# A change to a kernel

A Trainium2 kernel in raw Bass. Each change is traced through the code before it is run; then its result is given, and at the end why.

## The inputs

From the reference program:

~~~python
kernel_name = 'mk_xattn_ffn_d2_seqx_r2_98ad44'
~~~

The reference program's inputs, by name, type and shape:

~~~text
x: float32 [4, 1024, 512]
ctx_1024: float32 [4, 64, 512]
mask_BxS2_bf1: bool [4, 64]
L0_ffn_rhs: float32 [512, 512]
L1_xattn_Wq: float32 [512, 1024]
L1_xattn_Wk: float32 [512, 1024]
L1_xattn_Wv: float32 [512, 1024]
L1_xattn_Wo: float32 [1024, 512]
L1_xattn_inv_temp: float32 [16]
L1_ffn_router_w: float32 [2, 8, 512]
L1_ffn_router_b: float32 [2, 8]
L1_ffn_expert_w: float32 [2, 8, 512, 512]
L1_ffn_expert_b: float32 [2, 8, 512]
~~~

## The kernel

This version passes the check below. Parts that the changes do not touch are left out, as marked.

~~~python
import concourse.bass as bass
from concourse import mybir
from contextlib import ExitStack
P = 128
BATCH, SEQ, D = 4, 1024, 512
KV = 64
HEADS, DH = 16, 64
TOPK = 32
EXPERTS, LAYERS, CHOICES = 8, 2, 2
TOKENS = BATCH * SEQ
TILES = TOKENS // P
TPB = SEQ // P
DC = D // P
PAIRS = HEADS // 2
G = 2
GROUPS = TILES // G
GPB = GROUPS // BATCH
SLOTS = (CHOICES * TOKENS + EXPERTS * (P - 1)) // P
# ... lines 19 to 24 left out
TAKEN = -3.4e38
# ... lines 26 to 33 left out
AX = mybir.AxisListType
HELD = {}
def wait_for(eng, sem, count):
    eng.wait_ge(sem, count)
    if not isinstance(count, int):
        eng.sem_inc(HELD["waited"], 1)
def free_slot(eng, released, t, depth, per=1):
    if not isinstance(t, int) or t >= depth:
        wait_for(eng, released, (t - depth + 1) * per)
def pipeline(eng, count, stages, slots=2):
    first = min(lag for lag, _ in stages)
    last = max(lag for lag, _ in stages) + count
    cuts = {first, last}
    for lag, _ in stages:
        cuts |= {lag, lag + slots, lag + count}
    cuts = sorted(cuts)
    def window(w, place, live):
        for lag, stage in live:
            stage(w - lag, (place - lag) % slots)
    for a, b in zip(cuts, cuts[1:]):
        live = [(lag, stage) for lag, stage in stages if lag <= a < lag + count]
        looped = (b - a) // slots * slots if all(a - lag >= slots for lag, _ in live) else 0
        if looped >= 2 * slots:
            with eng.Fori(0, looped // slots) as body:
                for n in range(slots):
                    window(body * slots + (a + n), a + n, live)
            a += looped
        for w in range(a, b):
            window(w, w, live)
def build(nc, x, ctxT, ctx, mask, rhs, WqT, Wk, Wv, Wo, inv_temp, rwT, rb, ewT, eb, out):
    top = ExitStack()
    with top:
# ... lines 66 to 73 left out
            def sb(name, shape, dt=fp32):
                return stack.enter_context(nc.sbuf_tensor(name, shape, dt))
            def ps(name, shape, dt=fp32):
                return stack.enter_context(nc.psum_tensor(name, shape, dt))
            def sem(name):
                if not recycle:
                    return stack.enter_context(nc.semaphore(name))
                used.append(nc.alloc_semaphore(name))
                return used[-1]
            return stack, sb, ps, sem
        keep, sb, ps, sem = scope()
        top.enter_context(keep)
        X = sb("X", [P, TILES, D])
# ... lines 87 to 89 left out
        maskrow = sb("maskrow", [1, BATCH, HEADS // 2, KV], bf16)
# ... lines 91 to 96 left out
        with attention:
            KT = asb("KT", [P, PAIRS, BATCH * KV])
            VT = asb("VT", [P, PAIRS, BATCH * KV])
            kv_prep(nc, scope, KT, VT, ctxT, Wk, Wv, inv_temp)
            phase_a(nc, scope, X, x, ctxT, ctx, ident, mhalf)
            phase_b(nc, scope, X, rhs, identb, mhalf)
            phase_c(nc, scope, X, KT, VT, WqT, Wo, ident, mhalf, maskrow, onesrow)
        routing, rsb, _, _ = scope()
        with routing:
            R = Routing(rsb)
            W = rsb("expert_W", [P, EXPERTS, DC, D])
            for layer in range(LAYERS):
                route(nc, scope, R, layer, X, W, ident, mhalf, rwT, rb, ewT, hidden, made)
                experts(nc, scope, R, layer, W, ident, eb, hidden, made)
            combine(nc, scope, R, X, made, out)
def constants(nc, scope, ident, identb, mhalf, onesrow, maskrow, mask):
    stack, sb, ps, sem = scope()
    with stack:
        m8 = sb("m8", [1, BATCH, KV], u8)
# ... lines 116 to 134 left out
        def _(dve):
            dve.wait_ge(mask_in, 16)
            for n in range(HEADS // 2):
                dve.tensor_scalar(maskrow[0:1, :, n, :], m8[0:1, :, :], 1.0, -MASKED, ALU.subtract, ALU.mult)
def kv_prep(nc, scope, KT, VT, ctxT, Wk, Wv, inv_temp):
    stack, sb, ps, sem = scope()
    with stack:
        cT = sb("cT", [P, DC, BATCH * KV])
        wk = sb("wk", [P, DC, HEADS * DH])
        wv = sb("wv", [P, DC, HEADS * DH])
# ... lines 145 to 165 left out
        def _(pe):
# ... lines 167 to 169 left out
            for p in range(PAIRS):
                for w, acc, done, released in ((wk, pk, k_mm, k_out), (wv, pv, v_mm, v_out)):
                    free_slot(pe, released, p, 2)
                    for k in range(DC):
                        mm = pe.matmul(acc[:, p % 2, 0:BATCH * KV], w[:, k, p * P:(p + 1) * P], cT[:, k, :],
# ... lines 175 to 177 left out
        def _(act):
            act.wait_ge(it_done, 1)
            for p in range(PAIRS):
                act.wait_ge(k_mm, p + 1)
                act.activation(KT[:, p, :], pk[:, p % 2, 0:BATCH * KV], ACT.Identity,
                               scale=it8[:, p:p + 1]).then_inc(k_out, 1)
        @block.vector
        def _(dve):
            dve.wait_ge(it_in, 16)
            dve.tensor_scalar(it8[:, :], it[:, :], DH ** -0.5, None, ALU.mult).then_inc(it_done, 1)
            for p in range(PAIRS):
                dve.wait_ge(v_mm, p + 1)
                dve.tensor_copy(VT[:, p, :], pv[:, p % 2, 0:BATCH * KV]).then_inc(v_out, 1)
def rstd_steps(pool, rstd, nmr, mv, mhalf, chain, base, done):
    pool.tensor_scalar(rstd, mv[:, :, 1], LN_EPS, None, ALU.add).then_inc(chain, 1)
    pool.tensor_scalar(nmr, mv[:, :, 0], -1.0, None, ALU.mult).then_inc(chain, 1)
# ... lines 194 to 196 left out
    pool.tensor_tensor(nmr, nmr, rstd, ALU.mult).then_inc(done, 1)
def phase_a(nc, scope, X, x, ctxT, ctx, ident, mhalf):
    stack, sb, ps, sem = scope()
    with stack:
        DEEP = 4
        cT = sb("a_cT", [P, DC, BATCH * KV])
        cn = sb("a_cn", [KV, BATCH, D])
# ... lines 204 to 209 left out
        nmax = sb("a_nmax", [P, DEEP, G])
        probs = sb("a_probs", [P, DEEP, G, KV])
        Z = sb("a_Z", [P, DEEP, G])
        rZ = sb("a_rZ", [P, DEEP, G])
        pT = sb("a_pT", [KV, DEEP, G, P])
        psT = ps("a_psT", [P, G, DC, P])
        psS = ps("a_psS", [P, 2, 512])
# ... lines 217 to 228 left out
        nmax_done = sem("a_nmax_done")
# ... lines 230 to 237 left out
        S = psS[:, :, 0:G * KV].rearrange("p n (g s) -> p n g s", g=G)
        PT = psP[0:KV, :, 0:G * P].rearrange("p n (g s) -> p n g s", g=G)
        @block.sync
        def _(sp):
            sp.dma_start(cT[:, :, :], ctxT.rearrange("(k p) n -> p k n", p=P)).then_inc(c_in, 16)
            sp.dma_start(cn[:, :, :], ctx.rearrange("(b s) d -> s b d", b=BATCH)).then_inc(c_in, 16)
            def load(i, s):
                if not isinstance(i, int) or i >= DEEP:
                    wait_for(sp, x_in[s], (i // DEEP) * 16)
                sp.dma_start(X[:, bass.ds(i * G, G), :], xv[:, bass.ds(i * G, G), :]).then_inc(x_in[s], 16)
            pipeline(sp, GROUPS, [(0, load)], DEEP)
        @block.vector
        def _(dve):
            def stats(i, s):
                wait_for(dve, x_in[s], (i // DEEP + 1) * 16)
                free_slot(dve, rstd_done, i, DEEP)
                for g in range(G):
                    last = dve.bn_stats(bn[:, s, g, :], X[:, i * G + g, :])
# ... lines 256 to 260 left out
            def row_max(i, s):
                wait_for(dve, s_mm, i + 1)
                free_slot(dve, p_done, i, DEEP)
                dve.tensor_reduce(nmax[:, s, :], S[:, s % 2, :, :], AX.X, ALU.max, negate=True).then_inc(nmax_done, 1)
# ... lines 265 to 268 left out
            def residual(i, s):
                wait_for(dve, o_mm, i + 1)
                wait_for(dve, rZ_done, i + 1)
                for g in range(G):
                    xt = X[:, i * G + g, :]
                    last = dve.scalar_tensor_tensor(xt, psO[:, g, :], rZ[:, s, g:g + 1], xt, ALU.mult, ALU.add)
                last.then_inc(x_done, 1)
            pipeline(dve, GROUPS, [(4, row_max), (0, stats), (5, inverse), (6, residual)], DEEP)
        @block.gpsimd
        def _(pool):
            def rstds(i, s):
# ... lines 280 to 283 left out
            pipeline(pool, GROUPS, [(0, rstds)], DEEP)
        @block.scalar
        def _(act):
            def norm(i, s):
                wait_for(act, rstd_done, i + 1)
                free_slot(act, yT_mm, i, 2)
                for g in range(G):
                    last = act.activation(y[:, s % 2, g, :], X[:, i * G + g, :], ACT.Identity,
                                          bias=nmr[:, s, g:g + 1], scale=rstd[:, s, g:g + 1])
                last.then_inc(y_done, 1)
            def copy_yT(i, s):
                wait_for(act, yT_mm, i + 1)
                free_slot(act, s_mm, i, 2)
                act.activation(yT[:, s % 2, :, :, :], psT[:, :, :, :], ACT.Copy).then_inc(yT_done, 1)
            def exps(i, s):
                wait_for(act, nmax_done, i + 1)
                free_slot(act, pT_mm, i, DEEP)
                free_slot(act, rZ_done, i, DEEP)
                for g in range(G):
                    last = act.activation(probs[:, s, g, :], S[:, s % 2, g, :], ACT.Exp, bias=nmax[:, s, g:g + 1],
                                          accum_out=Z[:, s, g:g + 1])
                last.then_inc(p_done, 1)
            def copy_pT(i, s):
                wait_for(act, pT_mm, i + 1)
                free_slot(act, o_mm, i, DEEP)
                act.activation(pT[:, s, :, :], PT[:, s % 2, :, :], ACT.Copy).then_inc(pT_done, 1)
            pipeline(act, GROUPS, [(1, norm), (2, copy_yT), (4, exps), (5, copy_pT)], DEEP)
        @block.tensor
        def _(pe):
# ... lines 313 to 320 left out
            def scores(i, s):
                wait_for(pe, yT_done, i + 1)
                free_slot(pe, p_done, i, 2)
                for g in range(G):
                    for k in range(DC):
                        mm = pe.matmul(S[:, s % 2, g, :], yT[:, s % 2, g, k, :],
                                       cT[:, k, bass.ds((i // GPB) * KV, KV)], start=(k == 0), stop=(k == DC - 1))
# ... lines 328 to 340 left out
            pipeline(pe, GROUPS, [(2, transpose_y), (5, transpose_p), (6, values), (3, scores)], DEEP)
def phase_b(nc, scope, X, rhs, identb, mhalf):
    stack, sb, ps, sem = scope()
    with stack:
        DEEP = 4
# ... lines 346 to 357 left out
        scale = sb("b_scale", [P, 2 * DEEP, G])
# ... lines 359 to 388 left out
        def _(dve):
            dve.memset(minus_round[:, :], -ROUND).then_inc(w_chain, 1)
            dve.wait_ge(w_in, 16)
            dve.tensor_reduce(wabs[:, 0, :], w[:, :, :].rearrange("p k n -> p n k"), AX.X, ALU.max,
                              apply_absolute_value=True).then_inc(w_chain, 1)
            dve.wait_ge(wmax_done, 1)
            dve.tensor_scalar(wscale[:, :], wmax[:, :], 1e-12, 1.0 / INT8_MAX, ALU.max, ALU.mult).then_inc(w_chain, 1)
# ... lines 396 to 398 left out
            for k in range(DC):
                dve.tensor_tensor(w[:, k, :], w[:, k, :], winv[:, :], ALU.mult).then_inc(w_chain, 1)
# ... lines 401 to 406 left out
            def stats(i, s):
                free_slot(dve, rstd_done, i, DEEP)
                for g in range(G):
                    last = dve.bn_stats(bn[:, s, g, :], X[:, i * G + g, :])
# ... lines 411 to 415 left out
            def quantize(i, s):
                wait_for(dve, y_done, i + 1)
                dve.tensor_reduce(amax[:, s, :], y[:, s, :, :], AX.X, ALU.max,
                                  apply_absolute_value=True).then_inc(sc_chain, 1)
                wait_for(dve, sc_chain, i * 4 + 1)
                dve.tensor_scalar(scale[:, i % (2 * DEEP), :], amax[:, s, :], 1e-12, 1.0 / INT8_MAX, ALU.max,
                                  ALU.mult).then_inc(sc_chain, 1)
                wait_for(dve, sc_chain, i * 4 + 2)
                dve.reciprocal(inv[:, s, :], scale[:, i % (2 * DEEP), :]).then_inc(sc_chain, 1)
                wait_for(dve, sc_chain, i * 4 + 3)
                for g in range(G):
                    yt = y[:, s, g, :]
                    last = dve.tensor_scalar(yt, yt, inv[:, s, g:g + 1], INT8_MAX, ALU.mult, ALU.min)
                last.then_inc(sc_chain, 1)
                wait_for(dve, sc_chain, i * 4 + 4)
                dve.tensor_scalar(y[:, s, :, :], y[:, s, :, :], -INT8_MAX, ROUND, ALU.max,
                                  ALU.add).then_inc(v_done, 1)
            def rescale(i, s):
                wait_for(dve, o_mm, i + 1)
                free_slot(dve, x_done, i, 2)
                for g in range(G):
# ... lines 437 to 443 stand in the diff
            pool.partition_all_reduce(wmax[:, :], wabs[:, 0, :], P, bass.bass_isa.ReduceOp.max).then_inc(wmax_done, 1)
            def rstds(i, s):
                wait_for(pool, mv_done, i + 1)
                free_slot(pool, y_done, i, DEEP)
                rstd_steps(pool, rstd[:, s, :], nmr[:, s, :], mv[:, s, :, :], mhalf[:, 0:G],
                           chain, i * 3, rstd_done)
            def residual(i, s):
# ... lines 451 to 457 stand in the diff
                wait_for(act, rstd_done, i + 1)
                free_slot(act, q_done, i, DEEP)
                for g in range(G):
                    last = act.activation(y[:, s, g, :], X[:, i * G + g, :], ACT.Identity,
                                          bias=nmr[:, s, g:g + 1], scale=rstd[:, s, g:g + 1])
                last.then_inc(y_done, 1)
            def unround(i, s):
                wait_for(act, v_done, i + 1)
                free_slot(act, qT_mm, i, 2)
                act.activation(q[:, s % 2, :, :], y[:, s, :, :], ACT.Identity,
                               bias=minus_round[:, :]).then_inc(q_done, 1)
            def copy_qT(i, s):
                wait_for(act, qT_mm, i + 1)
                free_slot(act, o_mm, i, 2)
                act.activation(qT[:, s % 2, :, :, :], psT[:, s % 2, :, :, :], ACT.Copy).then_inc(qT_done, 1)
            act.wait_ge(w_chain, 1)
            pipeline(act, GROUPS, [(1, norm), (4, copy_qT), (3, unround)], DEEP)
        @block.tensor
        def _(pe):
# ... lines 477 to 481 left out
                    for k in range(DC):
                        mm = pe.transpose(psT[:, s % 2, g, k, :], q[:, s % 2, g, k * P:(k + 1) * P], identb[:, :])
                mm.then_inc(qT_mm, 1)
            def product(i, s):
                wait_for(pe, qT_done, i + 1)
                free_slot(pe, d_done, i, 2)
                for g in range(G):
                    for k in range(DC):
                        mm = pe.matmul(psO[:, s % 2, g, :], qT[:, s % 2, g, k, :], wq[:, k, :],
                                       start=(k == 0), stop=(k == DC - 1))
                mm.then_inc(o_mm, 1)
            pipeline(pe, GROUPS, [(4, transpose_q), (4, product)], DEEP)
# ... lines 494 to 499 stand in the diff
        KB = sb("c_KB", [P, 2, P])
        VB = sb("c_VB", [P, 2, P])
        wo = sb("c_wo", [P, 2, D])
        bn = sb("c_bn", [P, 2, 1, 6])
        mv = sb("c_mv", [P, 2, 1, 2])
        rstd = sb("c_rstd", [P, 2, 1])
        nmr = sb("c_nmr", [P, 2, 1])
# ... lines 507 to 515 stand in the diff
        den = sb("c_den", [P, HEADS])
        rden = sb("c_rden", [P, HEADS])
        aT = sb("c_aT", [P, PAIRS, P])
        psY = ps("c_psY", [P, DC, P])
        psS = ps("c_psS", [P, HEADS, KV])
        psA = ps("c_psA", [P, PAIRS, P])
        psO = ps("c_psO", [P, D])
        psM = ps("c_psM", [P, DC, P])
        psU = ps("c_psU", [P, D])
        wq_in = sem("c_wq_in")
        wo_in = sem("c_wo_in")
        blocks_zero = sem("c_blocks_zero")
        kb_done = sem("c_kb_done")
        vb_done = sem("c_vb_done")
        m_mm = sem("c_m_mm")
        m_done = sem("c_m_done")
        u_mm = sem("c_u_mm")
        u_done = sem("c_u_done")
        bn_done = sem("c_bn_done")
        mv_done = sem("c_mv_done")
        chain = sem("c_chain")
        rstd_done = sem("c_rstd_done")
        y_done = sem("c_y_done")
        yT_mm = sem("c_yT_mm")
# ... lines 540 to 547 stand in the diff
        den_done = sem("c_den_done")
        rden_done = sem("c_rden_done")
        a_done = sem("c_a_done")
        aT_mm = sem("c_aT_mm")
        aT_done = sem("c_aT_done")
        o_mm = sem("c_o_mm")
# ... lines 554 to 561 stand in the diff
            def load_wq(u, s):
                free_slot(sp, m_mm, u, 2)
                sp.dma_start(wq[:, s, :], WqT[bass.ds((u % PAIRS) * P, P), :]).then_inc(wq_in, 16)
                wait_for(sp, wq_in, (u + 1) * 16)
            def load_wo(u, s):
                free_slot(sp, u_mm, u, 2)
                sp.dma_start(wo[:, s, :], Wo[bass.ds((u % PAIRS) * P, P), :]).then_inc(wo_in, 16)
                wait_for(sp, wo_in, (u + 1) * 16)
            pipeline(sp, PREPS, [(-8, load_wq), (-5, load_wo)])
        @block.vector
        def _(dve):
            def stats(t, s):
                free_slot(dve, rstd_done, t, 2)
                dve.bn_stats(bn[:, s, 0, :], X[:, t, :]).then_inc(bn_done, 1)
                wait_for(dve, bn_done, t + 1)
                dve.bn_aggr(mv[:, s, 0, :], bn[:, s, 0, :]).then_inc(mv_done, 1)
            def residual(t, s):
# ... lines 579 to 615 stand in the diff
            def rstds(t, s):
                wait_for(pool, mv_done, t + 1)
# ... lines 618 to 627 stand in the diff
                pool.tensor_scalar(den[:, :], Z[:, :], NORM_EPS, None, ALU.mult).then_inc(den_chain, 1)
                wait_for(pool, den_chain, t + 1)
                pool.tensor_tensor(den[:, :], den[:, :], kept[:, :], ALU.add).then_inc(den_done, 1)
            def normalize(t, s):
                wait_for(pool, rden_done, t + 1)
                e = E[:, s, :, :]
# ... lines 634 to 640 stand in the diff
                wait_for(act, rstd_done, t + 1)
                free_slot(act, yT_mm, t, 1)
                act.activation(y[:, :], X[:, t, :], ACT.Identity, bias=nmr[:, s, :],
                               scale=rstd[:, s, :]).then_inc(y_done, 1)
            def copy_yT(t, s):
                wait_for(act, yT_mm, t + 1)
                free_slot(act, s_mm, t, 2)
                act.activation(yT[:, s, :, :], psY[:, :, :], ACT.Copy).then_inc(yT_done, 1)
            def copy_M(u, s):
                wait_for(act, m_mm, u + 1)
                act.activation(M[:, (u // PAIRS) % 2, :, bass.ds((u % PAIRS) * P, P)], psM[:, :, :],
                               ACT.Copy).then_inc(m_done, 1)
            def copy_U(u, s):
# ... lines 654 to 660 stand in the diff
                    last = act.activation(E[:, s, h, :], S[:, s, h, :], ACT.Exp, bias=nmax[:, h:h + 1],
                                          accum_out=Z[:, h:h + 1])
                last.then_inc(e_done, 1)
            def copy_aT(t, s):
                wait_for(act, aT_mm, t + 1)
                free_slot(act, o_mm, t, 1)
                act.activation(aT[:, :, :], psA[:, :, :], ACT.Copy).then_inc(aT_done, 1)
# ... lines 668 to 673 stand in the diff
                for h in range(2):
                    at = slice(h * DH, (h + 1) * DH)
                    last = act.activation(B[at, s, at], T[at, u % PAIRS, bass.ds((u // PAIRS) * KV, KV)],
                                          ACT.Copy)
                last.then_inc(done, 1)
            def spread_K(u, s):
                spread(u, s, KT, KB, m_mm, kb_done)
            def spread_V(u, s):
                spread(u, s, VT, VB, u_mm, vb_done)
            act.wait_ge(blocks_zero, 2)
            pipeline(act, TILES, [(5, copy_aT), (-8, spread_K), (-5, spread_V), (1, norm), (3, exps), (2, copy_S),
                                  (1, copy_yT), (-7, copy_M), (-4, copy_U)])
        @block.tensor
        def _(pe):
            def scores(t, s):
# ... lines 689 to 691 left out
                for n in range(2):
                    half = psS[:, n * HALF:(n + 1) * HALF, :]
# ... lines 694 to 717 left out
            def transpose_a(t, s):
                wait_for(pe, a_done, t + 1)
                free_slot(pe, aT_done, t, 1)
                a = E[:, s, :, :].rearrange("p h s -> p (h s)")
# ... lines 722 to 732 left out
            pipeline(pe, TILES, [(5, transpose_a), (2, scores), (5, values), (1, transpose_y), (-7, make_M),
                                 (-4, make_U)])
class Routing:
    def __init__(self, sb):
# ... lines 737 to 739 left out
        self.eid = sb("r_eid", [P, EXPERTS])
        self.follows = sb("r_follows", [P, EXPERTS, TILES])
        self.token = sb("r_token", [P, TILES])
        self.lane = sb("r_lane", [P, P], fp16)
        self.first = sb("r_first", [P, SLOTS], fp16)
        self.pos = sb("r_pos", [P, TILES, CHOICES], u32)
        self.tokens = sb("r_tokens", [P, SLOTS], u32)
        self.expert_of = sb("r_expert_of", [1, SLOTS], i32)
def gather_rows(pool, done, R, t, s, idx, picked, rows, made):
    pool.tensor_copy(idx[:, s, :, :], R.pos[:, bass.ds(t * G, G), :]).then_inc(picked, 1)
    wait_for(pool, picked, t + 1)
    for g in range(G):
        for c in range(CHOICES):
            pool.indirect_dma_start(rows[:, s, g, c, :], None, made,
                                    bass.IndirectOffsetOnAxis(ap=idx[:, s, g, c:c + 1], axis=0)).then_inc(done[s], 16)
def route(nc, scope, R, layer, X, W, ident, mhalf, rwT, rb, ewT, hidden, made):
    stack, sb, ps, sem = scope(recycle=True)
    with stack:
        L = f"r{layer}_"
        DEEP = 4
        PICKS = TILES * CHOICES
        CHUNK = 8
        CHUNKS = PICKS // CHUNK
        rw = sb(L + "rw", [P, DC, EXPERTS])
        rbr = sb(L + "rbr", [1, EXPERTS])
        rows = sb(L + "rows", [P, DEEP, G, CHOICES, D])
        h = rows[:, :, :, 0, :]
        hT = sb(L + "hT", [P, 2, G, DC, P])
        logits = sb(L + "logits", [P, TILES, EXPERTS])
        best = sb(L + "best", [P, TILES, 8])
        which = sb(L + "which", [P, TILES, 8], u32)
        whichf = sb(L + "whichf", [P, TILES, CHOICES])
        hot = sb(L + "hot", [P, TILES, CHOICES, EXPERTS])
        chosen = sb(L + "chosen", [P, TILES, EXPERTS], bf16)
        perm = sb(L + "perm", [P, EXPERTS, TILES])
        upto = sb(L + "upto", [P, EXPERTS, TILES])
        row = sb(L + "row", [P, TILES, EXPERTS])
        n_pad = sb(L + "n_pad", [P, EXPERTS], i32)
        n_cut = sb(L + "n_cut", [P, EXPERTS], i32)
        filled = sb(L + "filled", [P, EXPERTS])
        one = sb(L + "one", [P, EXPERTS])
        ends = sb(L + "ends", [P, EXPERTS])
        starts = sb(L + "starts", [P, EXPERTS])
        past = sb(L + "past", [1, SLOTS, EXPERTS])
        npast = sb(L + "npast", [1, SLOTS])
        rowf = sb(L + "rowf", [P, PICKS])
        lane_i = sb(L + "lane_i", [P, PICKS], u32)
        lane_f = sb(L + "lane_f", [P, PICKS])
        tile_f = sb(L + "tile_f", [P, PICKS])
        lane_hot = sb(L + "lane_hot", [P, 2, CHUNK, P], fp16)
        slot_tok = sb(L + "slot_tok", [P, 2, CHUNK, SLOTS], fp16)
        psT = ps(L + "psT", [P, 2, G, DC, P])
        psL = ps(L + "psL", [P, 512])
        psR = ps(L + "psR", [P, 512])
        psN = ps(L + "psN", [P, 512])
# ... lines 795 to 801 stand in the diff
        hT_done = sem(L + "hT_done")
        l_mm = sem(L + "l_mm")
        top = sem(L + "top")
# ... lines 805 to 810 stand in the diff
        RW = psR[:, 0:TILES * EXPERTS].rearrange("p (t e) -> p t e", t=TILES)
        NT = psN[:, 0:TILES * EXPERTS].rearrange("p (t e) -> p t e", t=TILES)
        if layer == 0:
            bn = sb(L + "bn", [P, DEEP, G, 6])
            mv = sb(L + "mv", [P, DEEP, G, 2])
            rstd = sb(L + "rstd", [P, DEEP, G])
            nmr = sb(L + "nmr", [P, DEEP, G])
            bn_done = sem(L + "bn_done")
            mv_done = sem(L + "mv_done")
            chain = sem(L + "rstd_chain")
            rstd_done = sem(L + "rstd_done")
        else:
            idx = sb(L + "idx", [P, DEEP, G, CHOICES], u32)
            picked = sem(L + "picked")
            rows_in = [sem(L + f"rows_in{n}") for n in range(DEEP)]
        block = stack.enter_context(nc.Block())
        hv = hidden.rearrange("(t p) d -> p t d", p=P)
        def free_rows(eng, i, s):
            free_slot(eng, hT_mm, i, DEEP)
            if not isinstance(i, int) or i >= DEEP:
                wait_for(eng, h_out[s], (i // DEEP) * 16)
        @block.sync
        def _(sp):
            sp.dma_start(rw[:, :, :], rwT[layer].rearrange("(k p) e -> p k e", p=P)).then_inc(w_in, 16)
            sp.dma_start(rbr[:, :], rb[layer:layer + 1, :]).then_inc(w_in, 16)
# ... lines 836 to 848 stand in the diff
                free_slot(dve, rstd_done, i, DEEP)
                for g in range(G):
                    last = dve.bn_stats(bn[:, s, g, :], X[:, i * G + g, :])
                last.then_inc(bn_done, 1)
                wait_for(dve, bn_done, i + 1)
                for g in range(G):
                    last = dve.bn_aggr(mv[:, s, g, :], bn[:, s, g, :])
                last.then_inc(mv_done, 1)
            def add_outputs(i, s):
                wait_for(dve, rows_in[s], (i // DEEP + 1) * (G * CHOICES * 16))
                dve.tensor_tensor(h[:, s, :, :], rows[:, s, :, 0, :], rows[:, s, :, 1, :], ALU.add).then_inc(h_done, 1)
            def spread(values, shape, axis):
                return values.unsqueeze(axis).to_broadcast(shape)
            dve.memset(one[:, :], 1.0).then_inc(c, 1)
            pipeline(dve, GROUPS, [(0, stats if layer == 0 else add_outputs)], DEEP)
            dve.wait_ge(l_mm, GROUPS)
            dve.tensor_copy(logits[:, :, :], LG).then_inc(top, 1)
            dve.wait_ge(top, 1)
            for t in range(TILES):
                last = dve.max(best[:, t, :], logits[:, t, :])
            last.then_inc(top, 1)
            dve.wait_ge(top, 2)
            for t in range(TILES):
                last = dve.max_index(which[:, t, :], best[:, t, :], logits[:, t, :])
            last.then_inc(top, 1)
            dve.wait_ge(top, 3)
            dve.tensor_copy(whichf[:, :, :], which[:, :, 0:CHOICES]).then_inc(top, 1)
            dve.wait_ge(top, 4)
            shape = [P, PICKS, EXPERTS]
            dve.tensor_tensor(hot[:, :, :, :].rearrange("p t c e -> p (t c) e"), spread(R.eid[:, :], shape, 1),
                              spread(whichf[:, :, :].rearrange("p t c -> p (t c)"), shape, 2),
                              ALU.is_equal).then_inc(top, 1)
            dve.wait_ge(top, 5)
# ... lines 882 to 885 left out
            dve.tensor_tensor_scan(upto[:, :, :].rearrange("p e t -> p (e t)"),
                                   R.follows[:, :, :].rearrange("p e t -> p (e t)"),
                                   perm[:, :, :].rearrange("p e t -> p (e t)"), 0.0, ALU.mult, ALU.add).then_inc(c, 1)
            dve.wait_ge(c, 3)
            dve.tensor_scalar(n_pad[:, :], upto[:, :, TILES - 1], float(P - 1), None, ALU.add).then_inc(c, 1)
            dve.tensor_tensor(perm[:, :, :], upto[:, :, :], perm[:, :, :], ALU.subtract).then_inc(c, 1)
# ... lines 892 to 896 left out
            dve.tensor_tensor_scan(ends[:, :], one[:, :], filled[:, :], 0.0, ALU.mult, ALU.add).then_inc(c, 1)
            dve.wait_ge(c, 8)
            dve.tensor_tensor(starts[:, :], ends[:, :], filled[:, :], ALU.subtract).then_inc(c, 1)
            shape = [1, SLOTS, EXPERTS]
            dve.tensor_tensor(past[:, :, :], spread(ends[0:1, :], shape, 1), spread(R.first[0:1, :], shape, 2),
                              ALU.is_le).then_inc(c, 1)
            dve.wait_ge(c, 9)
            dve.tensor_tensor(perm[:, :, :], perm[:, :, :], spread(starts[:, :], [P, EXPERTS, TILES], 2),
                              ALU.add).then_inc(c, 1)
            dve.wait_ge(c, 11)
            dve.tensor_tensor(row[:, :, :], RW, perm[:, :, :].rearrange("p e t -> p t e"), ALU.add).then_inc(c, 1)
            dve.wait_ge(c, 12)
            for n in range(CHOICES):
                dve.tensor_tensor(hot[:, :, n, :], hot[:, :, n, :], row[:, :, :], ALU.mult).then_inc(c, 1)
            dve.wait_ge(c, 12 + CHOICES)
            dve.tensor_reduce(rowf[:, :], hot[:, :, :, :].rearrange("p t c e -> p (t c) e"), AX.X, ALU.add).then_inc(c, 1)
            dve.wait_ge(c, 13 + CHOICES)
            dve.tensor_copy(R.pos[:, :, :].rearrange("p t c -> p (t c)"), rowf[:, :]).then_inc(c, 1)
            dve.wait_ge(c, 14 + CHOICES)
# ... lines 916 to 935 stand in the diff
        @block.gpsimd
        def _(pool):
            if layer == 0:
                pool.memset(R.ones[:, :], 1.0).then_inc(made_const, 1)
                pool.memset(R.ones1[:, :], 1.0)
                pool.memset(R.follows[:, :, :], 1.0).then_inc(made_const, 1)
                for out, step, size, base, lane in ((R.eid, 1, EXPERTS, 0, 0), (R.token, P, TILES, -TOKEN_ZERO, 1),
                                                    (R.lane, 1, P, 0, 0), (R.first, P, SLOTS, 0, 0)):
                    pool.iota(out[:, :], [[step, size]], base=base, channel_multiplier=lane,
                              allow_small_or_imprecise_dtypes=True).then_inc(made_const, 1)
                pool.wait_ge(made_const, 6)
                pool.affine_select(out=R.tri[:, :], in_=R.ones[:, :], compare_op=ALU.is_gt, fill=0.0, base=0,
                                   pattern=[[1, P]], channel_multiplier=-1).then_inc(made_const, 1)
                pool.memset(R.follows[:, :, 0:1], 0.0).then_inc(made_const, 1)
            def rstds(i, s):
                wait_for(pool, mv_done, i + 1)
                free_slot(pool, h_done, i, DEEP)
                rstd_steps(pool, rstd[:, s, :], nmr[:, s, :], mv[:, s, :, :], mhalf[:, 0:G], chain, i * 3, rstd_done)
            def fetch(i, s):
# ... lines 955 to 960 stand in the diff
                wait_for(act, rstd_done, i + 1)
                free_rows(act, i, s)
                for g in range(G):
                    last = act.activation(h[:, s, g, :], X[:, i * G + g, :], ACT.Identity,
                                          bias=nmr[:, s, g:g + 1], scale=rstd[:, s, g:g + 1])
                last.then_inc(h_done, 1)
            def copy_hT(i, s):
                wait_for(act, hT_mm, i + 1)
                free_slot(act, l_mm, i, 2)
                act.activation(hT[:, s % 2, :, :, :], psT[:, s % 2, :, :, :], ACT.Copy).then_inc(hT_done, 1)
            pipeline(act, GROUPS, [(1, norm), (2, copy_hT)] if layer == 0 else [(0, copy_hT)], DEEP)
        @block.tensor
        def _(pe):
            pe.wait_ge(w_in, 32)
            if layer == 0:
# ... lines 976 to 982 left out
                mm.then_inc(hT_mm, 1)
            def logit(i, s):
                wait_for(pe, hT_done, i + 1)
                for g in range(G):
                    at = psL[:, bass.ds((i * G + g) * EXPERTS, EXPERTS)]
                    pe.matmul(at, R.ones1[:, :], rbr[:, :], start=True, stop=False)
                    for k in range(DC):
                        mm = pe.matmul(at, hT[:, s % 2, g, k, :], rw[:, k, :], start=False, stop=(k == DC - 1))
                mm.then_inc(l_mm, 1)
            pipeline(pe, GROUPS, [(0, transpose_h), (1, logit)], DEEP)
            pe.wait_ge(chosen_done, 1)
            marks = chosen[:, :, :].rearrange("p t e -> p (t e)")
            pe.matmul(psR[:, 0:TILES * EXPERTS], R.tri[:, :], marks, start=True, stop=True)
# ... lines 996 to 1001 stand in the diff
                mm.then_inc(i_mm, 1)
def experts(nc, scope, R, layer, W, ident, eb, hidden, made):
    stack, sb, ps, sem = scope(recycle=True)
    with stack:
        L = f"e{layer}_"
        DEEP = 4
        bias = sb(L + "bias", [P, EXPERTS, D])
        idx = sb(L + "idx", [P, DEEP], u32)
        rows = sb(L + "rows", [P, DEEP, D])
        rT = sb(L + "rT", [P, 2, DC, P])
        y = sb(L + "y", [P, DEEP, D])
        psT = ps(L + "psT", [P, 2, DC, P])
        psO = ps(L + "psO", [P, 2, D])
# ... lines 1015 to 1024 left out
        def _(sp):
            sp.dma_start(bias[:, :, :], eb[layer:layer + 1, :, :].to_broadcast([P, EXPERTS, D])).then_inc(bias_in, 16)
            slot = made.rearrange("(t p) d -> t p d", p=P)
            def store(t, s):
                wait_for(sp, y_done, t + 1)
                sp.dma_start(slot[bass.ds(t, 1), :, :].rearrange("o p d -> (o p) d"), y[:, s, :]).then_inc(y_out[s], 16)
            pipeline(sp, SLOTS, [(0, store)], DEEP)
# ... lines 1032 to 1034 left out
        def _(dve):
            dve.wait_ge(bias_in, 16)
            def add_bias(t, s):
                e = dve.value_load(R.expert_of[0:1, bass.ds(t, 1)], min_val=0, max_val=EXPERTS - 1)
                wait_for(dve, o_mm, t + 1)
                if not isinstance(t, int) or t >= DEEP:
                    wait_for(dve, y_out[s], (t // DEEP) * 16)
                dve.tensor_tensor(y[:, s, :], psO[:, s % 2, :], bias[:, bass.ds(e, 1), :].rearrange("p o d -> p (o d)"),
                                  ALU.add).then_inc(y_done, 1)
            pipeline(dve, SLOTS, [(0, add_bias)], DEEP)
        @block.gpsimd
        def _(pool):
            def fetch(t, s):
                free_slot(pool, rT_mm, t, DEEP)
                pool.tensor_copy(idx[:, s:s + 1], R.tokens[:, bass.ds(t, 1)]).then_inc(picked, 1)
                wait_for(pool, picked, t + 1)
                pool.indirect_dma_start(rows[:, s, :], None, hidden,
                                        bass.IndirectOffsetOnAxis(ap=idx[:, s:s + 1], axis=0)).then_inc(rows_in[s], 16)
            pipeline(pool, SLOTS, [(0, fetch)], DEEP)
        @block.scalar
        def _(act):
            def copy_rT(t, s):
                wait_for(act, rT_mm, t + 1)
                free_slot(act, o_mm, t, 2)
                act.activation(rT[:, s % 2, :, :], psT[:, s % 2, :, :], ACT.Copy).then_inc(rT_done, 1)
            pipeline(act, SLOTS, [(0, copy_rT)], DEEP)
        @block.tensor
        def _(pe):
# ... lines 1063 to 1068 left out
            def product(t, s):
                e = pe.value_load(R.expert_of[0:1, bass.ds(t, 1)], min_val=0, max_val=EXPERTS - 1)
                wait_for(pe, rT_done, t + 1)
                free_slot(pe, y_done, t, 2)
                for k in range(DC):
                    mm = pe.matmul(psO[:, s % 2, :], rT[:, s % 2, k, :],
                                   W[:, bass.ds(e, 1), k, :].rearrange("p o d -> p (o d)"),
                                   start=(k == 0), stop=(k == DC - 1))
                mm.then_inc(o_mm, 1)
            pipeline(pe, SLOTS, [(0, transpose_rows), (1, product)], DEEP)
def combine(nc, scope, R, X, made, out):
    stack, sb, ps, sem = scope()
    with stack:
        DEEP = 4
        idx = sb("o_idx", [P, DEEP, G, CHOICES], u32)
        rows = sb("o_rows", [P, DEEP, G, CHOICES, D])
# ... lines 1085 to 1092 left out
        def _(pool):
            def fetch(i, s):
                if not isinstance(i, int) or i >= DEEP:
                    wait_for(pool, y_out[s], (i // DEEP) * 16)
                gather_rows(pool, rows_in, R, i, s, idx, picked, rows, made)
            pipeline(pool, GROUPS, [(0, fetch)], DEEP)
        @block.vector
        def _(dve):
            def add(i, s):
                wait_for(dve, rows_in[s], (i // DEEP + 1) * (G * CHOICES * 16))
# ... lines 1103 to 1105 left out
                dve.tensor_tensor(y, y, X[:, bass.ds(i * G, G), :], ALU.add).then_inc(y_done, 1)
            pipeline(dve, GROUPS, [(0, add)], DEEP)
        @block.sync
        def _(sp):
            def store(i, s):
                wait_for(sp, y_done, i + 1)
                sp.dma_start(ov[:, bass.ds(i * G, G), :], rows[:, s, :, 0, :]).then_inc(y_out[s], 16)
            pipeline(sp, GROUPS, [(0, store)], DEEP)
            for n in range(DEEP):
                sp.wait_ge(y_out[n], GROUPS // DEEP * 16)
def kernel(x, ctx_1024, mask_BxS2_bf1, L0_ffn_rhs, L1_xattn_Wq, L1_xattn_Wk, L1_xattn_Wv, L1_xattn_Wo,
# ... lines 1117 to 1120 left out
    ctx = np.asarray(ctx_1024).reshape(BATCH * KV, D)
    laid = {
# ... lines 1123 to 1134 left out
        "ewT": np.asarray(L1_ffn_expert_w).transpose(0, 1, 3, 2),
# ... lines 1136 to 1147 left out
~~~

## The check

Each version is built for the chip and then run in the instruction-level simulator with its race detector on. The run must end, and the outputs must be finite and agree with the reference within bounds. A version can fail by a data race, a semaphore race, a deadlock, NaN or inf, wrong values, a read of memory that it has not written, or a refusal by the build. The simulator fills memory that was never written with NaN and refuses most reads of bytes that still belong to an earlier tile. The race detector takes semaphore waits and drains, with what follows from them, as order. Queue order serves between TensorE's matmuls and transposes, except in the row-tile case below; on another engine it does not order a compute instruction's write after an earlier compute instruction's read, whatever the distance. It also counts as data races, when nothing orders them, two engines on one PSUM bank and 32-partition quadrant, reads included; two matmuls from different row tiles of one tiling mode into one bank and quadrant; and two Pool instructions in which different Q7 cores both read or both write the same 16 partitions, the cores being counted from each operand's start partition. A wait on an engine's compute instruction covers its earlier compute instructions. Most reads of SBUF or PSUM bytes last written under another tensor's name are refused, padding included.

## Change 1, to the kernel above

~~~diff
--- before.py
+++ after.py
@@ -437,7 +437,7 @@
                     last = dve.scalar_tensor_tensor(delta[:, s % 2, g, :], psO[:, s % 2, g, :],
                                                     scale[:, i % (2 * DEEP), g:g + 1], wscale[:, :], ALU.mult, ALU.mult)
                 last.then_inc(d_done, 1)
-            pipeline(dve, GROUPS, [(5, rescale), (2, quantize), (0, stats)], DEEP)
+            pipeline(dve, GROUPS, [(0, stats), (5, rescale), (2, quantize)], DEEP)
         @block.gpsimd
         def _(pool):
             pool.wait_ge(w_chain, 2)
@@ -451,7 +451,7 @@
                 wait_for(pool, d_done, i + 1)
                 xt = X[:, bass.ds(i * G, G), :]
                 pool.tensor_tensor(xt, delta[:, s % 2, :, :], xt, ALU.add).then_inc(x_done, 1)
-            pipeline(pool, GROUPS, [(0, rstds), (6, residual)], DEEP)
+            pipeline(pool, GROUPS, [(6, residual), (0, rstds)], DEEP)
         @block.scalar
         def _(act):
             def norm(i, s):
@@ -494,6 +494,7 @@
 def phase_c(nc, scope, X, KT, VT, WqT, Wo, ident, mhalf, maskrow, onesrow):
     stack, sb, ps, sem = scope()
     with stack:
+        HK = KV // 2
         M = sb("c_M", [P, 2, DC, HEADS * KV])
         U = sb("c_U", [P, 2, PAIRS, D])
         wq = sb("c_wq", [P, 2, D])
@@ -507,9 +508,12 @@
         y = sb("c_y", [P, D])
         yT = sb("c_yT", [P, 2, DC, P])
         S = sb("c_S", [P, 2, HEADS, KV])
-        W = sb("c_W", [P, HEADS, KV])
-        top8 = sb("c_top8", [P, 4, HEADS, 8])
         nmax = sb("c_nmax", [P, HEADS])
+        SN = sb("c_SN", [P, HEADS, HK])
+        W = sb("c_W", [P, 2, HEADS, HK])
+        top = sb("c_top", [P, 2, HEADS, HK // 2 + 1])
+        cut = sb("c_cut", [P, HEADS, HK // 2 + 1])
+        least = sb("c_least", [P, HEADS])
         E = sb("c_E", [P, 2, HEADS, KV])
         Z = sb("c_Z", [P, HEADS])
         kept = sb("c_kept", [P, HEADS])
@@ -540,8 +544,8 @@
         yT_done = sem("c_yT_done")
         s_mm = sem("c_s_mm")
         s_done = sem("c_s_done")
+        pads_done = sem("c_pads_done")
         topk = sem("c_topk")
-        nmax_done = sem("c_nmax_done")
         e_done = sem("c_e_done")
         kept_done = sem("c_kept_done")
         den_chain = sem("c_den_chain")
@@ -554,8 +558,7 @@
         x_done = sem("c_x_done")
         block = stack.enter_context(nc.Block())
         HALF = HEADS // 2
-        ROUNDS = TOPK // 8
-        STEPS = 2 * (2 * ROUNDS - 1)
+        STEPS = 11
         PREPS = BATCH * PAIRS
         @block.sync
         def _(sp):
@@ -579,37 +582,46 @@
                 wait_for(dve, o_mm, t + 1)
                 dve.tensor_tensor(X[:, t, :], psO[:, :], X[:, t, :], ALU.add).then_inc(x_done, 1)
             def select(t, s):
+                first = t * STEPS
                 wait_for(dve, s_done, t + 1)
-                free_slot(dve, nmax_done, t, 1)
-                for r in range(ROUNDS):
-                    if r:
+                free_slot(dve, e_done, t, 1)
+                low, neg_high = S[:, s, :, 0:HK], SN[:, :, :]
+                dve.scalar_tensor_tensor(W[:, 0, :, :], low, -1.0, neg_high, ALU.mult, ALU.min).then_inc(topk, 1)
+                dve.scalar_tensor_tensor(W[:, 1, :, :], neg_high, -1.0, low, ALU.mult, ALU.min).then_inc(topk, 1)
+                wait_for(dve, topk, first + 1)
+                dve.tensor_reduce(nmax[:, :], W[:, 0, :, :], AX.X, ALU.min).then_inc(topk, 1)
+                for step in range(3):
+                    for n in range(2):
+                        wait_for(dve, topk, first + 2 * step + n + 2)
                         for h in range(HEADS):
-                            if h % HALF == 0:
-                                wait_for(dve, topk, t * STEPS + 4 * r - 3 + h // HALF)
-                            last = dve.match_replace(W[:, h, :], top8[:, r - 1, h, :],
-                                                     (S[:, s, h, :] if r == 1 else W[:, h, :]), TAKEN)
-                            if h % HALF == HALF - 1:
-                                last.then_inc(topk, 1)
-                    for h in range(HEADS):
-                        if r and h % HALF == 0:
-                            wait_for(dve, topk, t * STEPS + 4 * r - 1 + h // HALF)
-                        last = dve.max(top8[:, r, h, :], (W[:, h, :] if r else S[:, s, h, :]))
-                        if h % HALF == HALF - 1:
-                            last.then_inc(topk, 1)
+                            at = n + 8 * (step // 2)
+                            eight = top[:, n, h, at:at + 8]
+                            if step == 1:
+                                last = dve.match_replace(W[:, n, h, :], eight, W[:, n, h, :], TAKEN)
+                            else:
+                                last = dve.max(eight, W[:, n, h, :])
+                        last.then_inc(topk, 1)
+                wait_for(dve, topk, first + 9)
+                dve.scalar_tensor_tensor(cut[:, :, :], top[:, 0, :, :], -1.0, top[:, 1, :, :], ALU.mult,
+                                         ALU.min).then_inc(topk, 1)
+                wait_for(dve, topk, first + 10)
+                dve.tensor_reduce(least[:, :], cut[:, :, :], AX.X, ALU.max).then_inc(topk, 1)
             def keep_top(t, s):
                 wait_for(dve, e_done, t + 1)
+                wait_for(dve, topk, (t + 1) * STEPS)
                 free_slot(dve, den_done, t, 1)
                 for h in range(HEADS):
-                    if h % HALF == 0:
-                        wait_for(dve, topk, t * STEPS + STEPS - 1 + h // HALF)
                     e = E[:, s, h, :]
-                    last = dve.scalar_tensor_tensor(e, S[:, s, h, :], top8[:, ROUNDS - 1, h, 7:8], e,
+                    last = dve.scalar_tensor_tensor(e, S[:, s, h, :], least[:, h:h + 1], e,
                                                     ALU.is_ge, ALU.mult, accum_out=kept[:, h:h + 1])
                 last.then_inc(kept_done, 1)
             def inverse(t, s):
                 wait_for(dve, den_done, t + 1)
                 free_slot(dve, a_done, t, 1)
                 dve.reciprocal(rden[:, :], den[:, :]).then_inc(rden_done, 1)
+            dve.memset(top[:, 0, :, HK // 2:], TAKEN).then_inc(pads_done, 1)
+            dve.memset(top[:, 1, :, 0:1], -TAKEN).then_inc(pads_done, 1)
+            dve.wait_ge(pads_done, 2)
             pipeline(dve, TILES, [(0, stats), (3, select), (4, inverse), (6, residual), (3, keep_top)])
         @block.gpsimd
         def _(pool):
@@ -618,10 +630,6 @@
                 free_slot(pool, y_done, t, 2)
                 rstd_steps(pool, rstd[:, s, :], nmr[:, s, :], mv[:, s, :, :], mhalf[:, 0:1],
                            chain, t * 3, rstd_done)
-            def negate_max(t, s):
-                wait_for(pool, topk, t * STEPS + 2)
-                free_slot(pool, e_done, t, 1)
-                pool.tensor_scalar(nmax[:, :], top8[:, 0, :, 0], -1.0, None, ALU.mult).then_inc(nmax_done, 1)
             def denominator(t, s):
                 wait_for(pool, kept_done, t + 1)
                 free_slot(pool, rden_done, t, 1)
@@ -634,7 +642,7 @@
                 pool.tensor_tensor(e, e, rden[:, :].unsqueeze(2).to_broadcast([P, HEADS, KV]), ALU.mult).then_inc(a_done, 1)
             pool.memset(KB[:, :, :], 0.0).then_inc(blocks_zero, 1)
             pool.memset(VB[:, :, :], 0.0).then_inc(blocks_zero, 1)
-            pipeline(pool, TILES, [(0, rstds), (3, negate_max), (4, normalize), (3, denominator)])
+            pipeline(pool, TILES, [(0, rstds), (4, normalize), (3, denominator)])
         @block.scalar
         def _(act):
             def norm(t, s):
@@ -654,7 +662,7 @@
                 wait_for(act, u_mm, u + 1)
                 act.activation(U[:, (u // PAIRS) % 2, u % PAIRS, :], psU[:, :], ACT.Copy).then_inc(u_done, 1)
             def exps(t, s):
-                wait_for(act, nmax_done, t + 1)
+                wait_for(act, topk, t * STEPS + 3)
                 free_slot(act, den_done, t, 1)
                 free_slot(act, aT_mm, t, 2)
                 for h in range(HEADS):
@@ -668,6 +676,9 @@
             def copy_S(t, s):
                 wait_for(act, s_mm, t + 1)
                 free_slot(act, kept_done, t, 2)
+                if not isinstance(t, int) or t >= 1:
+                    wait_for(act, topk, t * STEPS - 9)
+                act.activation(SN[:, :, :], psS[:, :, HK:], ACT.Copy, scale=-1.0)
                 act.activation(S[:, s, :, :], psS[:, :, :], ACT.Copy).then_inc(s_done, 1)
             def spread(u, s, T, B, used, done):
                 free_slot(act, used, u, 2)
@@ -795,7 +806,7 @@
         psI = ps(L + "psI", [P, 512])
         made_const = sem(L + "const")
         w_in = sem(L + "w_in")
-        W_in = [sem(L + f"W_in{e}") for e in range(EXPERTS)]
+        W_in = sem(L + "W_in")
         h_done = sem(L + "h_done")
         h_out = [sem(L + f"h_out{n}") for n in range(DEEP)]
         hT_mm = sem(L + "hT_mm")
@@ -805,6 +816,8 @@
         chosen_done = sem(L + "chosen_done")
         n_mm = sem(L + "n_mm")
         c = sem(L + "chain")
+        lane_ready = sem(L + "lane_ready")
+        lane_done = sem(L + "lane_done")
         slot_done = sem(L + "slot_done")
         i_mm = sem(L + "i_mm")
         LG = psL[:, 0:TILES * EXPERTS].rearrange("p (t e) -> p t e", t=TILES)
@@ -836,13 +849,15 @@
             def store_h(i, s):
                 wait_for(sp, h_done, i + 1)
                 sp.dma_start(hv[:, bass.ds(i * G, G), :], h[:, s, :, :]).then_inc(h_out[s], 16)
-            for e in range(EXPERTS):
-                sp.dma_start(W[:, e, :, :], ewT[layer, e].rearrange("(k p) n -> p k n", p=P)).then_inc(W_in[e], 16)
-            pipeline(sp, GROUPS, [(0, store_h)], DEEP)
+            def load_W(i, s):
+                if s % 2 == 0:
+                    e = i // 2
+                    sp.dma_start(W[:, bass.ds(e, 1), :, :],
+                                 ewT[layer][bass.ds(e, 1), :, :].rearrange("e (k p) n -> p e k n", p=P)).then_inc(W_in, 16)
+            pipeline(sp, GROUPS, [(0, store_h), (0, load_W)], DEEP)
             for n in range(DEEP):
                 sp.wait_ge(h_out[n], GROUPS // DEEP * 16)
-            for e in range(EXPERTS):
-                sp.wait_ge(W_in[e], 16)
+            sp.wait_ge(W_in, EXPERTS * 16)
         @block.vector
         def _(dve):
             def stats(i, s):
@@ -916,20 +931,19 @@
             dve.tensor_scalar(lane_i[:, :], R.pos[:, :, :].rearrange("p t c -> p (t c)"), P - 1, None,
                               ALU.bitwise_and).then_inc(c, 1)
             dve.wait_ge(c, 15 + CHOICES)
-            dve.tensor_copy(lane_f[:, :], lane_i[:, :]).then_inc(c, 1)
+            dve.tensor_copy(lane_f[:, :], lane_i[:, :]).then_inc(lane_ready, 1)
+            dve.wait_ge(lane_ready, 1)
+            dve.tensor_tensor(tile_f[:, :], rowf[:, :], lane_f[:, :], ALU.subtract).then_inc(c, 1)
             dve.wait_ge(c, 16 + CHOICES)
-            dve.tensor_tensor(tile_f[:, :], rowf[:, :], lane_f[:, :], ALU.subtract).then_inc(c, 1)
-            dve.wait_ge(c, 17 + CHOICES)
             for n in range(CHUNKS):
                 free_slot(dve, i_mm, n, 2)
                 for i in range(CHUNK):
                     at = n * CHUNK + i
-                    dve.tensor_scalar(lane_hot[:, n % 2, i, :], R.lane[:, :], lane_f[:, at:at + 1], None, ALU.is_equal)
                     last = dve.tensor_scalar(slot_tok[:, n % 2, i, :], R.first[:, :], tile_f[:, at:at + 1],
                                              R.token[:, at // CHOICES:at // CHOICES + 1], ALU.is_equal, ALU.mult)
                 last.then_inc(slot_done, 1)
             dve.tensor_reduce(npast[:, :], past[:, :, :], AX.X, ALU.add).then_inc(c, 1)
-            dve.wait_ge(c, 18 + CHOICES)
+            dve.wait_ge(c, 17 + CHOICES)
             dve.tensor_scalar(R.expert_of[:, :], npast[:, :], float(EXPERTS - 1), None, ALU.min)
             dve.wait_ge(i_mm, CHUNKS)
             dve.tensor_scalar(R.tokens[:, :], psI[:, 0:SLOTS], float(TOKEN_ZERO), None, ALU.add)
@@ -955,6 +969,14 @@
                 free_rows(pool, i, s)
                 gather_rows(pool, rows_in, R, i, s, idx, picked, rows, made)
             pipeline(pool, GROUPS, [(0, rstds if layer == 0 else fetch)], DEEP)
+            pool.wait_ge(lane_ready, 1)
+            for n in range(CHUNKS):
+                free_slot(pool, i_mm, n, 2)
+                for i in range(CHUNK):
+                    at = n * CHUNK + i
+                    last = pool.tensor_scalar(lane_hot[:, n % 2, i, :], R.lane[:, :], lane_f[:, at:at + 1], None,
+                                              ALU.is_equal)
+                last.then_inc(lane_done, 1)
         @block.scalar
         def _(act):
             def norm(i, s):
@@ -996,6 +1018,7 @@
             pe.matmul(psN[:, 0:TILES * EXPERTS], R.ones[:, :], marks, start=True, stop=True).then_inc(n_mm, 1)
             for n in range(CHUNKS):
                 pe.wait_ge(slot_done, n + 1)
+                pe.wait_ge(lane_done, n + 1)
                 for i in range(CHUNK):
                     mm = pe.matmul(psI[:, 0:SLOTS], lane_hot[:, n % 2, i, :], slot_tok[:, n % 2, i, :],
                                    start=(n == 0 and i == 0), stop=(n == CHUNKS - 1 and i == CHUNK - 1))
~~~

### Trace

1. The hunks, in order.
- phase_b DVE: list becomes `(0, stats), (5, rescale), (2, quantize)`.
- phase_b Pool: `residual` is placed before `rstds`.
- phase_c buffers: `top8` leaves; `SN`, two-plane `W`, `top`, `cut`, `least` arrive; `HK` = 32.
- phase_c semaphores: `nmax_done` leaves, `pads_done` arrives, `STEPS` = 11.
- phase_c `select`/`keep_top`: a new threshold over 32 pairs, with pads memset before the pipeline.
- phase_c Pool: `negate_max` leaves. ACT: `exps` waits on `topk`; `copy_S` also writes `SN`.
- route: one `W_in`; weight loads join the SP pipeline; `lane_hot` moves to Pool under `lane_ready` and `lane_done`; `c` counts shift by one.

2. phase_b order: can it deadlock? In window w, DVE runs stats(w), rescale(w-5), quantize(w-2).
- stats(w) needs rstds(w-4).
- rescale(w-5) needs product(w-5), PE window w-1, and residual(w-7), Pool window w-1.
- quantize(w-2) needs norm(w-2), ACT window w-1.
- Pool residual(w-6) needs rescale(w-6), DVE window w-1; rstds(w) then needs stats(w), first in its DVE window.

Every need points to an earlier window or to an entry already reachable. No cycle.

3. phase_b data: does any reuse rest on the old order? `scale` slot i%8 is read by rescale(i-8) at window i-3 and rewritten by quantize(i) at window i+2. quantize(i-1), at window i+1, waits `sc_chain` on its own engine, which covers everything earlier. `mv` and `bn` slots are guarded by `rstd_done`, `rstd` slots by `y_done`, `delta` by `x_done`. The X groups differ: w against w-6. Ordered.

4. Is the new threshold the 32nd largest of 64? `W[:,0]` = min(-low, -high) = -max of a pair; `W[:,1]` = min(high, low). With i pairs wholly inside the top 32, i pairs are wholly outside, so i is at most 16. Let b be the maxima ascending and a the minima descending. The answer is the maximum over i = 0..16 of min(b(i+1), a(i)), with a(0) and b(17) as plus infinity. Each candidate has 32-i maxima and i minima at or above it, so none exceeds the answer; at i = 16 the sixteen minima bring their own sixteen maxima.

The columns: `at = n + 8 * (step // 2)` gives 0 and 8 for n = 0, and 1 and 9 for n = 1. So plane 0 holds -b(1..16) in 0..15 and TAKEN in 16; plane 1 holds +3.4e38 in 0 and a(1..16) in 1..16. `cut` negates plane 0 and takes the minimum; `least` takes the maximum. Negation and min are exact in fp32, so `S >= least` keeps the right entries. `nmax` = min of `W[:,0]` is minus the row maximum. Values agree.

5. `topk` counts within a tile:
- the two scalar_tensor_tensors give 1 and 2;
- `nmax` waits 1 and gives 3;
- step 0 waits 2, 3 and gives 4, 5;
- step 1 waits 4, 5 and gives 6, 7;
- step 2 waits 6, 7 and gives 8, 9;
- `cut` waits 9 and gives 10;
- `least` waits 10 and gives 11.

Does `match_replace` on plane 0 overwrite W while `nmax` reads it? It waits 4, which covers 3. All increments are DVE's, in FIFO order, so no foreign increment meets a wait. `STEPS = 11` matches.

6. Across tiles. select(t) writes W after select(t-1) waited for 10, which covers step 2's reads. `top` writes follow a wait beyond the previous 11. `least` is read by keep_top(t-1), which precedes select(t) on the queue; its rewrite waits `first + 10`, whose increments come later than those reads. `nmax` is guarded by `free_slot(dve, e_done, t, 1)`. All closed by counted waits.

7. `SN` has one slot. copy_S(t) waits `t * STEPS - 9` = (t-1)*11 + 2, the second and last reader of SN in select(t-1). For t = 1 that is 2; t = 2, 13; t = 31, 332. At t = 0 there is no earlier reader. select(t) waits `s_done`, on the ACT instruction after the SN write, so both are covered. S itself is still guarded by `kept_done`.

Could the added wait lock? ACT window w runs exps(w-3) before copy_S(w-2). exps already waits for `t * STEPS + 3` of select(w-3), beyond the 2 that copy_S needs. select(w-3) needs copy_S(w-3) and exps(w-4), both from window w-1. No cycle.

8. exps waits `t * STEPS + 3`, exactly the `nmax` increment, replacing `nmax_done`. keep_top waits `(t + 1) * STEPS`, so `least` has landed. Nothing printed still names `top8` or `nmax_done`.

9. Never-written bytes: `cut` reads all 17 columns of both planes. Sixteen come from `max`, the other from a memset, followed by `dve.wait_ge(pads_done, 2)`. All written under the name `top`.

10. Operands: `max` and `match_replace` take 32-wide rows and groups of eight. The SN copy reads PSUM from ACT, before the instruction whose `s_done` signals S, and writes SBUF; the Trainium skill's ScalarE page has ACTIVATE apply a scale before the function, so scale -1.0 fits Copy. Growth is 9472 - 6144 = 3328 bytes per partition. The large phase_c buffers with X, KT and VT sum to roughly 195 KiB, against about 208 KiB usable by the skill's SBUF page. Unseen small buffers would need over 10 KiB.

11. load_W: GROUPS = 16, slots 4. Windows 0..3 are unrolled, then Fori runs 3 trips over 4..15. Even s gives i = 0, 2, 4, ..., 14, so e = 0..7, each once. Source [128, 1, 4, 512] matches `W[:, ds(e,1), :, :]`. Could the shared `W_in` be met early? The only wait is `EXPERTS * 16` = 128, the whole total, so no partial count satisfies it. W's readers are in the next block, after this wait. store_h depends on nothing from the loads.

12. lane_hot on Pool: `R.lane` is an iota covered by `pool.wait_ge(made_const, 6)` in layer 0 and by an earlier phase in layer 1. `lane_f` is ordered by `lane_ready`. Operands are SBUF, start at partition 0 and touch no PSUM, so every Q7 core stays on its own partitions. Slot n%2 reuse waits `i_mm` at n-1; PE waits `lane_done` n+1 besides `slot_done` n+1. For n = 7: Pool waits 6, PE waits 8 of each. DVE's `lane_f` does not wait on Pool's new loop, so no cycle.

13. `c` counts: `lane_i` reaches 15 + CHOICES; `lane_f` now moves `lane_ready`; `tile_f` reaches 16, `npast` 17. The waits read 16 and 17. `tile_f` waits `lane_ready` before reading `lane_f`. Consistent.

14. No fault found. The riskiest access is ACT's rewrite of the single `SN`, closed by `wait_for(act, topk, t * STEPS - 9)`; next is the dynamic weight DMA, closed by the full-total wait. The remaining doubt is builder acceptance of that 4-D dynamic DMA and of Pool's pointer-scalar `is_equal`. The forecast is a pass.

Verdict before the run: it passes the check (chance of passing: 85 in 100).

### Result

The version passed the check.

## Why change 1 passed

A near version produced NaN or inf:

~~~text
NonfiniteError: dt.float32@c_S_set+512:[[2048, 128], [1, 64]]_acted has 3 nonfinite elements, 0.03662109375%
~~~

From that version to this one:

~~~diff
--- before.py
+++ after.py
@@ -509,4 +509,5 @@
         yT = sb("c_yT", [P, 2, DC, P])
         S = sb("c_S", [P, 2, HEADS, KV])
+        nmax = sb("c_nmax", [P, HEADS])
         SN = sb("c_SN", [P, HEADS, HK])
         W = sb("c_W", [P, 2, HEADS, HK])
@@ -558,5 +559,5 @@
         block = stack.enter_context(nc.Block())
         HALF = HEADS // 2
-        STEPS = 10
+        STEPS = 11
         PREPS = BATCH * PAIRS
         @block.sync
@@ -588,7 +589,9 @@
                 dve.scalar_tensor_tensor(W[:, 0, :, :], low, -1.0, neg_high, ALU.mult, ALU.min).then_inc(topk, 1)
                 dve.scalar_tensor_tensor(W[:, 1, :, :], neg_high, -1.0, low, ALU.mult, ALU.min).then_inc(topk, 1)
+                wait_for(dve, topk, first + 1)
+                dve.tensor_reduce(nmax[:, :], W[:, 0, :, :], AX.X, ALU.min).then_inc(topk, 1)
                 for step in range(3):
                     for n in range(2):
-                        wait_for(dve, topk, first + 2 * step + n + 1)
+                        wait_for(dve, topk, first + 2 * step + n + 2)
                         for h in range(HEADS):
                             at = n + 8 * (step // 2)
@@ -599,8 +602,8 @@
                                 last = dve.max(eight, W[:, n, h, :])
                         last.then_inc(topk, 1)
-                wait_for(dve, topk, first + 8)
+                wait_for(dve, topk, first + 9)
                 dve.scalar_tensor_tensor(cut[:, :, :], top[:, 0, :, :], -1.0, top[:, 1, :, :], ALU.mult,
                                          ALU.min).then_inc(topk, 1)
-                wait_for(dve, topk, first + 9)
+                wait_for(dve, topk, first + 10)
                 dve.tensor_reduce(least[:, :], cut[:, :, :], AX.X, ALU.max).then_inc(topk, 1)
             def keep_top(t, s):
@@ -664,5 +667,5 @@
                 free_slot(act, aT_mm, t, 2)
                 for h in range(HEADS):
-                    last = act.activation(E[:, s, h, :], S[:, s, h, :], ACT.Exp, bias=top[:, 0, h, 0:1],
+                    last = act.activation(E[:, s, h, :], S[:, s, h, :], ACT.Exp, bias=nmax[:, h:h + 1],
                                           accum_out=Z[:, h:h + 1])
                 last.then_inc(e_done, 1)
@@ -675,5 +678,5 @@
                 free_slot(act, kept_done, t, 2)
                 if not isinstance(t, int) or t >= 1:
-                    wait_for(act, topk, t * STEPS - 8)
+                    wait_for(act, topk, t * STEPS - 9)
                 act.activation(SN[:, :, :], psS[:, :, HK:], ACT.Copy, scale=-1.0)
                 act.activation(S[:, s, :, :], psS[:, :, :], ACT.Copy).then_inc(s_done, 1)
~~~

The near version broke at the exponential's shift. `nmax` is now taken by `dve.tensor_reduce(nmax[:, :], W[:, 0, :, :], AX.X, ALU.min)`. `W[:, 0]` holds minus each pair's maximum, so its minimum is minus the row maximum. With `bias=nmax[:, h:h + 1]` every exponent is at most 0, and exp stays at or below 1. The rule comes from the code and fp32's range.

The near version used `bias=top[:, 0, h, 0:1]`. `dve.max` puts the largest value first, here minus the smallest of the 32 pair maxima. The largest score then has an exponent equal to its distance above that smallest pair maximum, and exp overflows fp32 past about 88.7. The message names an activation reading `c_S_set` with a [128, 64] shape, the shape of `S[:, s, h, :]`, and 3 nonfinite elements of 8192. That fits a few large spreads in one head, likely infinities; the message does not say inf or NaN.

Adding the reduce shifts the counts: `STEPS` 11, `first + 9`, `first + 10` and `t * STEPS - 9` agree. `exps` waits `t * STEPS + 3`, the reduce's own increment.

On a chip. No chip run of this version is shown, and a pass in the simulator leaves that open.

The trace in hindsight. The forecast was right. Step 4 decided it: "`nmax` = min of `W[:,0]` is minus the row maximum", together with the exact pair threshold. Steps 5, 7 and 8 close the counts, and these recount correctly.

Step 10 is false in one figure: "sum to roughly 195 KiB". X (64), KT and VT (16) and the printed phase_c buffers come to about 189 KiB; the growth of 3328 bytes is right. The room against 208 KiB is then about 19 KiB, so its "over 10 KiB" still holds, and the pass settles the fit.

Step 8 is too wide in "Nothing printed still names `top8` or `nmax_done`": phase_a still prints its own `nmax_done = sem("a_nmax_done")` and uses it. The sentence holds for phase_c, which is what the change needs.

Step 14 ranked `SN` reuse as riskiest and did not mention the exponential's range, which is where the near version failed. The pass settles its doubt over the weight DMA and Pool's `is_equal`.

To carry over. When a softmax shift is taken from sorted or negated data, check that it is minus the row maximum: the largest of negated pair maxima is minus the smallest one, and exp can then overflow.
